# A change to a kernel

A Trainium2 kernel in Tile. Each change is traced through the code before it is run; then its result is given, and at the end why.

## The inputs

From the reference program:

~~~python
kernel_name = 'mk_gnn_preln_d1_gnn_r16_0e191d'
~~~

The reference program's inputs, by name, type and shape:

~~~text
x: float32 [3125, 768]
src: int32 [53125]
dst: int32 [53125]
L0_gnn_W1: float32 [768, 1024]
L0_gnn_a_src1: float32 [4, 256]
L0_gnn_a_dst1: float32 [4, 256]
L0_gnn_b1: float32 [1024]
L0_gnn_g1: float32 [1024]
L0_gnn_be1: float32 [1024]
L0_gnn_Wr1: float32 [768, 1024]
L0_gnn_br1: float32 [1024]
L0_gnn_W2: float32 [1024, 768]
L0_gnn_a_src2: float32 [1, 768]
L0_gnn_a_dst2: float32 [1, 768]
L0_gnn_b2: float32 [768]
L0_gnn_g2: float32 [768]
L0_gnn_be2: float32 [768]
L0_gnn_Wr2: float32 [1024, 768]
L0_gnn_br2: float32 [768]
~~~

## The kernel

This version passes the check below. Parts that the changes do not touch are left out, as marked.

~~~python
from contextlib import ExitStack
import concourse.bass as bass
import concourse.tile as tile
from concourse import mybir
from concourse.bass import ds
from concourse.masks import make_identity
from concourse._compat import with_exitstack
F32 = mybir.dt.float32
F32R = mybir.dt.float32r
BF16 = mybir.dt.bfloat16
F8 = mybir.dt.float8e4
I32 = mybir.dt.int32
I16 = mybir.dt.int16
AF = mybir.ActivationFunctionType
OP = mybir.AluOpType
AX = mybir.AxisListType
PSUM = bass.MemoryType.PSUM
DRAM = bass.MemoryType.DRAM
# ... lines 19 to 22 left out
SLOPE = 0.2
EPS = 1e-5
BIG = 1e30
J = 17
S = J * 128
# ... lines 28 to 30 left out
WIN = 640
FROM = [0, 5, 9, 13]
POS = [FROM[j % 4] + j // 4 for j in range(J)]
CLASSES = [(0, 5, 0), (5, 9, 1), (9, 13, 2), (13, 17, 3)]
HOT = 3264
@with_exitstack
def preln_gat2_kernel(
# ... lines 38 to 41 left out
    W2, a_src2, a_dst2, b2, g2, be2, Wr2, br2,
    out,
):
    pool = ctx.enter_context(tc.tile_pool(name="flag", bufs=1))
    flag = pool.tile([1, 1], I32, name="flag")
    in_order(tc, x, src, dst, W1, a_src1, a_dst1, b1, g1, be1, Wr1, br1,
             W2, a_src2, a_dst2, b2, g2, be2, Wr2, br2, out, flag)
    other = tc.nc.values_load(flag[0:1, 0:1], min_val=0, max_val=1)
    with tc.If(other > 0):
        any_order(tc, x, src, dst, W1, a_src1, a_dst1, b1, g1, be1, Wr1, br1,
                  W2, a_src2, a_dst2, b2, g2, be2, Wr2, br2, out)
@with_exitstack
def in_order(
# ... lines 55 to 58 left out
    W2, a_src2, a_dst2, b2, g2, be2, Wr2, br2,
    out, flag,
):
    nc = tc.nc
    N, D = x.shape
    E = src.shape[0]
    H, C1 = a_src1.shape
    HC = H * C1
    C2 = W2.shape[1]
    P = 128
    NB = -(-N // P)
    LAST = N - (NB - 1) * P
    Q = 125
    F = E // Q
# ... lines 73 to 79 stand in the diff
    NG = n_late // 2
    late_in = [late[2 * i:2 * i + 2] for i in range(NG)]
    late_in[-1] += late[2 * NG:]
    WIDE = 2 * P + LAST
    assert late[-1] == NB - 1 and n_late % 2 == 1
    JL = 4 * -(-LAST // 32)
    NQ = 4 * NB
    W = WIN + 64
    EV = -(-E // 32)
    assert F * Q == E and NQ <= 128 and N < CODE - 2 and (NB + 1) * P * CODE < 1 << 24
    assert HOT >= S + WIN + J * NB
# ... lines 91 to 94 left out
    def tiles_of(b):
        return J if b < NB - 1 else JL
    const = ctx.enter_context(tc.tile_pool(name="const", bufs=1))
    dram = ctx.enter_context(tc.tile_pool(name="dram", bufs=1, space=DRAM))
    table1 = dram.tile([N, HC], F32, name="table1")
    table2 = dram.tile([N, C2], F32, name="table2")
# ... lines 101 to 107 stand in the diff
    src16_d = dram.tile([NB * S], I16, name="src16_d")
    slo16_d = dram.tile([NB * S], I16, name="slo16_d")
    keep_d = dram.tile([H * NB, S + 2], BF16, name="keep_d")
    near_d = dram.tile([NB * S + 2], BF16, name="near_d")
    hot_d = dram.tile([NB, 128, HOT], F8, name="hot_d")
    parts_d = dram.tile([2, C2], F32, name="parts_d")
    ident = const.tile([128, 128], F32, name="ident")
    make_identity(nc, ident)
    ident_b = const.tile([128, 128], BF16, name="ident_b")
    nc.vector.tensor_copy(ident_b, ident)
    ones_r = const.tile([2, P], F32R, name="ones_r")
    nc.vector.tensor_scalar(ones_r, ident[0:2, :P], 0.0, 1.0, op0=OP.mult, op1=OP.add)
    eps = const.tile([128, 1], F32, name="eps")
    nc.vector.memset(eps, EPS)
    iota_i = const.tile([128, 128], I32, name="iota_i")
    nc.gpsimd.iota(iota_i, pattern=[[1, 128]], base=0, channel_multiplier=0)
    iota_f = const.tile([128, 128], F32, name="iota_f")
    nc.vector.tensor_copy(iota_f, iota_i)
    node_i = const.tile([128, 1], I32, name="node_i")
    nc.gpsimd.iota(node_i, pattern=[[0, 1]], base=0, channel_multiplier=1)
    node_f = const.tile([128, 1], F32, name="node_f")
    nc.vector.tensor_copy(node_f, node_i)
    view = const.tile([128, 1], I32, name="view")
    ahead_s = const.tile([128, 1], F32, name="ahead_s")
# ... lines 132 to 137 stand in the diff
    quarter_f = const.tile([128, 1], F32, name="quarter_f")
    nc.vector.tensor_copy(quarter_f, quarter_i)
    mine = const.tile([128, 4], BF16, name="mine")
    nc.vector.tensor_scalar(mine, iota_f[:, :4], quarter_f, None, op0=OP.is_equal)
    asad1 = const.tile([P, NB, 2 * H], F32, name="asad1")
    asad2 = const.tile([P, NB, 2], F32, name="asad2")
    for t in (asad1, asad2):
        nc.gpsimd.memset(t[:, NB - 1, :], 0.0)
    mark = const.tile([128, 1], F32, name="mark")
    flag_f = const.tile([1, 1], F32, name="flag_f")
    def bcast(vec, n, parts=P):
        return bass.AP(tensor=vec.tensor, offset=vec.offset, ap=[[0, parts], [1, n]])
# ... lines 150 to 163 left out
    def split_biases(pool):
        v = pool.tile([128, C2 // 128], F32, name="ball_v")
        nc.sync.dma_start(v, br2.rearrange("(p c) -> p c", p=128))
        u = pool.tile([128, C2 // 128], F32, name="ball_u")
        nc.sync.dma_start(u, be2.rearrange("(p c) -> p c", p=128))
        nc.vector.tensor_add(v, v, u)
        hi = pool.tile([128, C2 // 128], F32R, name="ball_hi")
        nc.vector.tensor_copy(hi, v)
        lo = pool.tile([128, C2 // 128], F32R, name="ball_lo")
        nc.vector.tensor_sub(lo, v, hi.bitcast(F32))
        for i, t in enumerate((hi, lo)):
# ... lines 175 to 179 left out
    def divided(pool, v, shape, name, by=P):
        t = pool.tile(shape, F32, name=name + "t")
        nc.vector.tensor_scalar(t, v, 1.0 / by, -0.5 + 0.5 / by, op0=OP.mult, op1=OP.add)
        ti = pool.tile(shape, I32, name=name + "i")
        nc.vector.tensor_copy(ti, t)
        q = pool.tile(shape, F32, name=name + "q")
        nc.vector.tensor_copy(q, ti)
        nc.vector.scalar_tensor_tensor(t, q, -float(by), v, op0=OP.mult, op1=OP.add)
        up = pool.tile(shape, F32, name=name + "u")
        nc.vector.tensor_scalar(up, t, float(by), None, op0=OP.is_ge)
        nc.vector.tensor_add(q, q, up)
        nc.vector.tensor_scalar(up, t, 0.0, None, op0=OP.is_lt)
        nc.vector.tensor_sub(q, q, up)
        nc.vector.scalar_tensor_tensor(t, q, -float(by), v, op0=OP.mult, op1=OP.add)
        return q, t
    def edge_list(ep, pe):
# ... lines 196 to 198 left out
        end = ep.tile([1, 1], I32, name="end")
# ... lines 200 to 212 left out
        own = ep.tile([Q, F], F32, name="own")
# ... lines 214 to 222 left out
        nc.gpsimd.dma_start(views_d, bass.AP(tensor=pk_d.tensor, offset=pk_d.offset, ap=[[32, EV], [1, W]]))
        yield
        cnt = ep.tile([Q, NQ + 3], F32, name="cnt")
        first = ep.tile([Q, 1], I32, name="first")
# ... lines 227 to 283 left out
        nc.vector.tensor_reduce(flag_f, bad, axis=AX.X, op=OP.max)
        nc.vector.tensor_copy(flag, flag_f)
        at = ep.tile([1, NQ], I32, name="at")
        nc.vector.tensor_scalar(at, over, 0.0, float(E - 1), op0=OP.max, op1=OP.min)
        low = ep.tile([1, NQ], I32, name="low")
        nc.vector.tensor_scalar(low, at, 31, None, op0=OP.bitwise_and)
        two = ep.tile([1, 2, NQ], F32, name="two")
        nc.vector.tensor_copy(two[:, 1], low)
        nc.vector.tensor_scalar(at, at, 5, None, op0=OP.logical_shift_right)
# ... lines 293 to 299 left out
    def windows(pe):
        with tc.tile_pool(name="cw", bufs=1, side="right", reuse_waits="tile") as ep:
            n = NQ
            w = ep.tile([n, W], I32, name="w_in")
            nc.gpsimd.indirect_dma_start(
                out=w, out_offset=None, in_=views_d[:, :],
                in_offset=bass.IndirectOffsetOnAxis(ap=view[:n, 0:1], axis=0))
# ... lines 307 to 356 left out
            for i, d in enumerate((rel16_d, src16_d, slo16_d)):
                for q in range(4):
                    e = WIN if q == 3 else 512
                    nc.sync.dma_start(d.rearrange("(b f) -> b f", f=S)[:, 512 * q:512 * q + e], r16[q::4, i, :e])
        with tc.tile_pool(name="wn", bufs=1, side="right", reuse_waits="tile") as ep:
            k16 = ep.tile([NB, S], I16, name="k16")
            nc.sync.dma_start(k16, rel16_d.rearrange("(b f) -> b f", f=S))
            s16 = ep.tile([NB, S], I16, name="s16")
            nc.sync.dma_start(s16, src16_d.rearrange("(b f) -> b f", f=S))
            for _ in range(3):
                yield
            for t, to in ((k16, rel_s), (s16, idx_s)):
                tf = ep.tile([NB, S], F32, tag="tf", name="tf")
# ... lines 370 to 374 left out
                for _ in range(3):
# ... lines 376 to 380 left out
            for o, e, j in CLASSES:
# ... lines 382 to 384 left out
            keep = ep.tile([NB, S + 2], BF16, tag="tf", name="keep")
            nc.vector.memset(keep, 0.0)
            nc.vector.tensor_tensor(keep[:, 1:S], k16[:, 1:], k16[:, :S - 1], OP.is_equal)
            for h in range(H):
                nc.sync.dma_start(keep_d[h * NB:(h + 1) * NB, :], keep)
            nc.sync.dma_start(near_d[:NB * S].rearrange("(b f) -> b f", f=S), keep[:, :S])
            nc.sync.dma_start(near_d[NB * S:], keep[:1, :2])
    def last_slots(pool, upto):
        nc.vector.tensor_scalar(upto, upto, -1.0, 0.0, op0=OP.add, op1=OP.max)
        nc.vector.tensor_scalar(upto, upto, float(S - 1), None, op0=OP.min)
# ... lines 395 to 404 stand in the diff
            q.dma_start(t[:, i, :], bcast(a, heads * cols, 128))
        return [t[:, i, :] for i in range(4)]
    def fold(abs_, w, nk, heads, cols, to):
        for h in range(heads):
            cs = slice(h * cols, (h + 1) * cols)
            for k in range(nk):
                for m in range(2):
                    nc.vector.scalar_tensor_tensor(abs_[2 + m][:, cs], w[:, k, cs], 1.0, abs_[m][:, cs],
# ... lines 413 to 415 left out
    def norm_steps(pool, z, n, apart=1):
        f = n // 2
        P = z.shape[0]
# ... lines 419 to 423 left out
        for _ in range(apart):
# ... lines 425 to 427 left out
        for _ in range(apart // 2 + 1):
            yield
        rstd = pool.tile([128, 1], F32, name="bn_rs")[:P]
        nc.vector.reciprocal(rstd, sd)
# ... lines 432 to 440 left out
    def window(pool, b):
        t = pool.tile([128, WIN], I16, name="near", bufs=3)
        for q in range(4):
            o = b * S + 512 * q
            nc.sync.dma_start(t[32 * q:32 * q + 32], rel16_d[o:o + WIN][None, :].to_broadcast([32, WIN]))
        return t
    def one_hot(pool, list_, n, name, bufs=3):
        oh = pool.tile([128, n], BF16, name=name, bufs=bufs)
        nc.vector.tensor_scalar(oh, list_, node_f, None, op0=OP.is_equal)
# ... lines 450 to 454 left out
    def own_products(heads, pp, oh, tabd_b, bufs=1):
        n = 6 * heads
        pd = pp.tile([128, 512], F32, name="pd", bufs=bufs)[:, :J * n]
# ... lines 458 to 463 left out
    def own_values(own, b, pd):
        nc.vector.tensor_reduce(own[:, :, :, b].rearrange("p j v -> p v j"), pd, axis=AX.X, op=OP.add)
    def source_values(heads, al, b, pp, nq, G, oh, tabs, ohh, pick):
        for j0 in range(0, J, G):
            n = min(G, J - j0)
            pq = pp.tile([128, 512], F32, name="pq", bufs=nq)
            q = pq[:, :n * heads * NB].rearrange("p (j h b) -> p j h b", h=heads, b=NB)
# ... lines 471 to 475 left out
            nc.vector.tensor_tensor(
                pick[:, j0:j0 + n], q,
                ohh[:, j0:j0 + n, None, :].to_broadcast([128, n, heads, NB]), OP.mult)
# ... lines 479 to 554 stand in the diff
            f = v.rearrange("p j b -> p (j b)")
            nc.vector.scalar_tensor_tensor(f, f, SLOPE, f, op0=OP.mult, op1=OP.max)
        def filled(n):
            for _ in range(n):
                next(fill, None)
        a_s, a_d = own[:, :, 0, :], own[:, :, 1, :]
        C = WIN // 128
        R = 4 * NB
        pen = sr.tile([R, WIN + 1], BF16, name="pen")
        for q in range(4):
            nc.sync.dma_start(pen[q * NB:(q + 1) * NB], bass.AP(
                tensor=near_d.tensor, offset=near_d.offset + 512 * q, ap=[[S, NB], [1, WIN + 1]]))
        nc.vector.tensor_scalar(pen, pen, -1.0, BIG, op0=OP.add, op1=OP.mult)
        xs = sr.tile([R, WIN], F32, name="xs")
        fw = sr.tile([R, WIN], F32, name="fw")
        bw = sr.tile([R, WIN], F32, name="bw")
        eo = sr.tile([128, J, NB], F32, name="eo")
        m = sr.tile([128, J, NB], F32, name="m")
        for c0 in range(0, C, 4):
            n = min(4, C - c0)
            pq = pp.tile([128, 512], F32, name="pq", bufs=3)
            for c in range(n):
                o = FROM[c] + c0 // 4
                nc.tensor.transpose(pq[:R, c * 128:(c + 1) * 128], wide[:, o:o + 4].rearrange("p j b -> p (j b)"), ident)
            nc.scalar.activation(xs[:, c0 * 128:(c0 + n) * 128], pq[:R, :n * 128], AF.Copy)
        filled(steps[0])
        nc.vector.tensor_add(eo, a_s, a_d)
        leaky(eo)
        nc.vector.tensor_add(al, al, a_d)
        leaky(al)
        nc.vector.tensor_tensor_scan(fw, pen[:, 0:WIN], xs, -BIG, op0=OP.add, op1=OP.max)
        nc.vector.tensor_tensor_scan(bw[:, ::-1], pen[:, 1:WIN + 1][:, ::-1], xs[:, ::-1], -BIG, op0=OP.add, op1=OP.max)
        nc.vector.tensor_max(fw, fw, bw)
        most, edge = [pp.tile([128, 512], F32, name="pq", bufs=3) for _ in range(2)]
        def back(t, o, c):
            nc.tensor.transpose(t[:, o:o + R], fw[:, c * 128:(c + 1) * 128], ident[:R, :R])
# ... lines 591 to 593 left out
        filled(steps[1])
        nc.vector.tensor_max(m, most[:, :J * NB].rearrange("p (j b) -> p j b", b=NB), a_s)
        nc.vector.tensor_max(m[:, 1:4], m[:, 1:4], edge[:, :3 * NB].rearrange("p (j b) -> p j b", b=NB))
        nc.vector.tensor_add(m, m, a_d)
        leaky(m)
        nc.vector.tensor_sub(al, al, m)
        nc.scalar.activation(share, al, AF.Exp)
        nc.vector.tensor_sub(eo, eo, m)
# ... lines 602 to 608 stand in the diff
        running = []
# ... lines 610 to 615 stand in the diff
            due += pace[k]
# ... lines 617 to 624 stand in the diff
            if heads == 1:
                at = pa[:r, 1, f:f + 3]
                v = gp.tile([P, 4], F32, name="v", bufs=2)[:r]
                nc.vector.tensor_scalar(v[:, 0:1], at[:, 1:2], 0.1, 2.0, op0=OP.is_lt, op1=OP.mult)
                nc.vector.tensor_scalar(v[:, 1:2], at[:, 1:2], 0.1, None, op0=OP.max)
                nc.vector.reciprocal(v[:, 1:2], v[:, 1:2])
                nc.vector.scalar_tensor_tensor(v[:, 2:3], at[:, 2:3], v[:, 1:2], v[:, 0:1], op0=OP.mult, op1=OP.add)
                nc.vector.tensor_scalar(v[:, 3:4], at[:, 0:1], v[:, 2:3], 1e-16, op0=OP.add, op1=OP.add)
# ... lines 633 to 647 stand in the diff
            w = gp.tile([128, heads, 64], F32, name="w", bufs=12 if heads == 1 else 11)[:, :, :hi - lo]
            if heads == 1:
                nc.vector.tensor_scalar(w[:, 0, :], iota_f[:, lo:hi], rel_s[:, c:c + 1], al[:, POS[j], 0, b:b + 1],
                                        op0=OP.is_equal, op1=OP.mult)
            else:
                oh = gp.tile([128, 64], F32, name="oh", bufs=4)[:, :hi - lo]
                nc.vector.tensor_scalar(oh, iota_f[:, lo:hi], rel_s[:, c:c + 1], None, op0=OP.is_equal)
                nc.vector.tensor_tensor(w, oh[:, None, :].to_broadcast([128, heads, hi - lo]),
                                        al[:, POS[j], :, b:b + 1].to_broadcast([128, heads, hi - lo]), OP.mult)
            return w
        with tc.manual_schedule(engines={PE, ACT, DVE}):
# ... lines 659 to 665 stand in the diff
                for k, js in enumerate(ROUNDS):
                    made, ends = [], []
                    for j in js:
                        if j >= tiles_of(b):
                            continue
                        g = gp.tile([128, width], F32, name="g", bufs=ahead)
                        nc.gpsimd.indirect_dma_start(
                            out=g, out_offset=None, in_=table[:, :],
                            in_offset=bass.IndirectOffsetOnAxis(ap=idx_s[:, b * J + j:b * J + j + 1], axis=0))
                        w = weights_of(b, j)
                        for i, q in enumerate(QUARTERS[j]):
                            if q <= last_q:
                                made.append((q, w[:, :, 32 * i:32 * i + 32], g))
                                if heads == 1:
# ... lines 680 to 689 stand in the diff
                            to = (o // f, q)
                            nc.tensor.matmul(pa[32 * q:32 * q + 32, o // f, o % f:o % f + n], w[:, o // cols, :],
                                             g[:, o:o + n], start=to not in opened, stop=False,
                                             skip_group_check=True)
                            opened.add(to)
                    for q, w, v in ends:
# ... lines 696 to 702 stand in the diff
                k = (k + 1) % len(ROUNDS)
    with tc.tile_pool(name="m1", bufs=1) as mp:
        al1 = mp.tile([128, J, H, NB], F32, name="al1")
        wa2 = mp.tile([128, NK2, 2], F32, name="wa2s")
        W1C = HC + 2 * H
        br1_c = by_chunk(br1, mp, NK2, "br1_c")
        with tc.tile_pool(name="h0", bufs=1) as hp, tc.tile_pool(name="pm1", bufs=1, space=PSUM) as pm1, \
                ExitStack() as right, tc.manual_schedule(engines={PE}):
            w1 = mp.tile([128, NK1, W1C], F32, tag="W", name="w1")
            ring = mp.tile([128, NK1 * HC // D, D], F32, tag="B", name="ring")
            AHEAD = NK1 * HC // D
            h0, groups, later_in = {}, [], {}
            so = right.enter_context(tc.tile_pool(name="so1", bufs=1, side="right"))
            own = so.tile([128, J, 2 * H, NB], F32, name="own")
            tabs = so.tile([P, 3, H, NB], BF16, name="tabs")
            cnt = so.tile([128, NB], F32, name="cnt")
            with tc.tile_pool(name="w1", bufs=1) as wp, tc.tile_pool(name="d1", bufs=2) as dp, \
                    tc.tile_pool(name="pd1", bufs=1, space=PSUM) as pp, \
# ... lines 721 to 742 left out
                def flip(b):
# ... lines 744 to 750 left out
                    else:
                        i = soon.index(b)
                        if i % GB == 0:
                            groups.append(hp.tile([128, NK1, GB * P], F32, name=f"h0g{i // GB}"))
# ... lines 755 to 767 left out
                C = W1C // 3
# ... lines 769 to 796 left out
                def fold_w2():
                    with tc.tile_pool(name="wf", bufs=2, side="right", reuse_waits="tile") as fp:
# ... lines 799 to 817 left out
                def own_lookups():
                    with tc.tile_pool(name="sd1", bufs=1, side="right", reuse_waits="tile") as sb:
# ... lines 820 to 824 left out
                        def table(b0, b1):
# ... lines 826 to 851 left out
                def beside():
                    with tc.tile_pool(name="fa", bufs=1, side="right", reuse_waits="tile") as ap:
# ... lines 854 to 856 left out
                    with tc.tile_pool(name="el", bufs=1, side="right", reuse_waits="tile") as ep:
# ... lines 858 to 869 left out
                for b in range(-2, NB + 1):
                    if b == -2:
                        nc.vector.memset(w1[:, :, 0:HC:C], 0.0)
                        for i in range(3):
                            cs = slice(i * C, min((i + 1) * C, HC))
# ... lines 875 to 885 left out
                    for i in range(3):
                        if b > 0:
                            next(products_, None)
                            next(products_, None)
                        if i < quota.get(b, 2 if b < 13 else 3):
                            next(work, None)
                wr1 = mp.tile([128, NK1, HC], F32, tag="B", name="wr1")
                for k in range(NK1):
                    nc.sync.dma_start(wr1[:, k, :], Wr1[k * 128:(k + 1) * 128, :])
                def early():
                    for gi in range(EARLY):
                        for m in range(NK2):
# ... lines 898 to 910 left out
                fill = early()
                split_biases(mp)
                for _ in products_:
                    pass
                for _ in range(6):
# ... lines 916 to 922 stand in the diff
                    pick = scr[:, :n].rearrange("p (j h b) -> p j h b", h=H, b=NB)
                    def ends_of_lists():
                        of_i = sb.tile([128, 128], I32, name="of_i")
                        nc.vector.tensor_scalar(of_i, iota_i, 5, None, op0=OP.logical_shift_right)
# ... lines 927 to 929 left out
                        nc.vector.tensor_scalar(tri, iota_f, node_f, None, op0=OP.is_ge)
                        yield
                        same = sb.tile([128, 128], F32, name="same")
# ... lines 933 to 935 left out
                        nc.vector.tensor_scalar(spot, of_f[:4], node_f[:4], None, op0=OP.is_equal)
# ... lines 937 to 939 left out
                        held_p = pp.tile([128, 512], F32, name="pq", bufs=4)
                        nc.tensor.matmul(held_p[:NB, :4], cnt, mine_f, start=True, stop=True)
                        held = sb.tile([NB, 4], F32, name="held")
# ... lines 943 to 949 left out
                                                    op0=OP.max)
                        yield
                        begin_p = pp.tile([128, 512], F32, name="pq", bufs=4)
                        nc.tensor.transpose(begin_p[:4, :NB], begin, ident[:NB, :NB])
# ... lines 954 to 959 stand in the diff
                        upto = sb.tile([128, NB], F32, name="upto")
                        nc.vector.tensor_copy(upto, upto_p[:, :NB])
                        yield
                        yield from last_slots(sb, upto)
                    slots = ends_of_lists()
                    for b in range(NB):
                        for _ in range(4 + b % 2):
                            next(fill, None)
                        t = sb.tile([128, S], I16, name="s", bufs=2)
                        nc.sync.dma_start(t, slo16_d[b * S:(b + 1) * S][None, :].to_broadcast([128, S]))
                        ohs = one_hot(sb, t, S, "ohs")
                        nc.gpsimd.dma_start(hot_d[b, :, :S], ohs)
                        ohh = sb.tile([128, J, NB], BF16, name="ohh", bufs=3)
                        nc.vector.tensor_tensor(
                            ohh, iota_f[:, None, :NB].to_broadcast([128, J, NB]),
                            hi_s[:, b * J:(b + 1) * J, None].to_broadcast([128, J, NB]), OP.is_equal)
                        nc.gpsimd.dma_start(hot_d[b, :, S + WIN:S + WIN + J * NB], ohh.rearrange("p j b -> p (j b)"))
                        source_values(H, al1, b, pp, 4, group_of(H), ohs, tabs, ohh, pick)
                        next(slots, None)
# ... lines 979 to 990 stand in the diff
                    n = cols_of(i)
                    t = loaded[i, k] = wp.tile([128, WIDE], F32, name="h0k", bufs=NK1 + 1)
                    nc.sync.dma_start(t[:, :n], h0T_d[i][:, k, :n])
            for k in range(NK1):
                load(0, k)
            b1_b = wp.tile([P, HC], F32, name="b1_b")
# ... lines 997 to 1004 stand in the diff
                    held = [b for g in late_in[:i] for b in g]
                    while len([b for b in held if b not in gone]) + len(members) > 4:
                        yield
                    for b in members:
                        made[b] = ep.tile([128, NK2, P], F32, name="r1l", bufs=4)
                    for m in range(NK2):
                        pm = pp.tile([128, 512], F32, name="pr", bufs=2)
                        for k in range(NK1):
                            nc.tensor.matmul(pm[:, :n], wr1[:, k, m * 128:(m + 1) * 128], loaded[i, k][:, :n],
                                             start=(k == 0), stop=(k == NK1 - 1))
                            if m == NK2 - 1:
                                load(i + 1, k)
                            if k == NK1 - 1:
                                for t, b in enumerate(members):
                                    r = rows_of(b)
                                    nc.scalar.activation(made[b][:, m, :r], pm[:, t * P:t * P + r], AF.Identity,
                                                         bias=br1_c[:, m:m + 1])
                                    if m == NK2 - 1:
                                        whole.add(b)
# ... lines 1024 to 1031 stand in the diff
                        next(more, None)
                    rt = made[b]
# ... lines 1034 to 1040 stand in the diff
                yield
                hT = ep.tile([128, NK2, P], F32, name="h1T")
                def flip(k0):
                    pt = pp.tile([128, 512], F32, name="p2", bufs=2).rearrange("p (k n) -> p k n", n=128)
                    for k in range(4):
                        nc.tensor.transpose(pt[:, k, :r], z[:, (k0 + k) * 128:(k0 + k + 1) * 128], ident[:r, :r])
                    return pt
                def turn(k0, pt):
                    for k in range(4):
                        nc.scalar.activation(hT[:, k0 + k, :r], pt[:, k, :r], AF.Relu,
                                             bias=be1_c[:, k0 + k:k0 + k + 1], scale=g1_c[:, k0 + k:k0 + k + 1])
                    nc.vector.tensor_add(hT[:, k0:k0 + 4, :r], hT[:, k0:k0 + 4, :r], rt[:, k0:k0 + 4, :r])
                halves = flip(0), flip(4)
                yield
                turn(0, halves[0])
                turn(4, halves[1])
                gone.add(b)
                nc.sync.dma_start(h1T_d[b][:, :, :r], hT[:, :, :r])
                yield
                row = ep.tile([P, C2], F32, name="row2")[:r]
                halves = [(0, 384), (384, R2 - 384)]
                pms = [pp.tile([128, 512], F32, name="p2", bufs=2)[:r] for _ in range(2)]
                for k in range(NK2):
                    for pm, (o, n) in zip(pms, halves):
                        nc.tensor.matmul(pm[:, :n], hT[:, k, :r], w2[:, k, o:o + n],
                                         start=(k == 0), stop=(k == NK2 - 1))
                    if k in (2, 5, 7):
                        yield
                for pm, (o, n) in zip(pms, halves):
                    nc.scalar.activation(row[:, o:o + 384], pm[:, :384], AF.Copy)
# ... lines 1071 to 1077 stand in the diff
        ends2 = mp.tile([128, J, NB, 3], F32, name="ends2")
        nc.vector.memset(ends2[:, :, :, 0:1], 1.0)
        ball_r = bias_rows(mp, "ball_r")
        FIRST = 2
        xrs = {}
        loaded = {}
        def load(b):
            if b < NB and b not in loaded:
                h1 = mp.tile([128, NK2, P], F32, name="h1", bufs=3)
                r = rows_of(b)
                nc.sync.dma_start(h1[:, :, :r], h1T_d[b][:, :, :r])
                xr = xrs[b] = mp.tile([128, C2], F32, name="xr", bufs=FIRST + 4)
                load_rows(nc.sync, xr, x, b)
                loaded[b] = h1, xr
        def residual(b, apart):
            h1, xr = loaded.pop(b)
            r = rows_of(b)
            pms = [pr.tile([P, 512], F32, name=f"pr{i}", bufs=2)[:r] for i in range(2)]
            for k in range(NK2):
                for i, pm in enumerate(pms):
# ... lines 1098 to 1100 left out
            for i, pm in enumerate(pms):
                nc.tensor.matmul(pm[:, :384], ones_r[:, :r], ball_r[:, i * 384:(i + 1) * 384], start=False, stop=True)
            for _ in range(apart):
                yield
            for i, pm in enumerate(pms):
                cs = slice(i * 384, (i + 1) * 384)
                nc.vector.tensor_add(xr[:r, cs], pm[:, :384], xr[:r, cs])
        def ahead_of(first, end, apart):
            load(first)
            load(first + 1)
            for b in range(first, end):
                load(b + 2)
                yield from residual(b, apart)
        wr2 = mp.tile([128, NK2, C2], F32, name="wr2")
        with tc.tile_pool(name="ps2", bufs=1, space=PSUM, reuse_waits="tile") as pp:
            fill = ahead_of(0, FIRST, 5)
            with tc.tile_pool(name="so2", bufs=1, side="right", reuse_waits="tile") as so, \
                    tc.manual_schedule(engines={PE}):
                own = so.tile([128, J, 2, NB], F32, name="own")
                wide = so.tile([128, J, NB], F32, name="wide")
                al = wide[:, :, None, :]
                with tc.tile_pool(name="sb2", bufs=2, side="right", reuse_waits="tile") as sb:
# ... lines 1123 to 1144 left out
                with tc.tile_pool(name="sr2", bufs=1, side="right", reuse_waits="tile") as sr:
# ... lines 1146 to 1148 left out
        more = ahead_of(FIRST, NB, 3)
        each = (NB - FIRST) * (NK2 + 3) / ((NB - 1.5) * len(ROUNDS))
        with tc.tile_pool(name="w3", bufs=1, reuse_waits="tile") as wp, tc.tile_pool(name="e2", bufs=2, reuse_waits="tile") as ep, \
                tc.tile_pool(name="g2", bufs=1, reuse_waits="tile") as gp, tc.tile_pool(name="pg2", bufs=1, space=PSUM, reuse_waits="tile") as pp:
# ... lines 1153 to 1174 left out
):
    nc = tc.nc
    N, D = x.shape
    E = src.shape[0]
    H, C1 = a_src1.shape
    HC = H * C1
    C2 = W2.shape[1]
    P = 125
    NB = N // P
    NT = E // P
    TB = 5
    KB = NT // TB
    CR = NT // TB
    assert NB * P == N and NT * P == E and KB * TB == NT and NB <= P and CR <= 128
    R1, R2 = HC + H, C2 + 4
    NK1, NK2 = D // 128, HC // 128
# ... lines 1191 to 1193 left out
    const = ctx.enter_context(tc.tile_pool(name="const", bufs=1))
    state = ctx.enter_context(tc.tile_pool(name="state", bufs=1))
    dram = ctx.enter_context(tc.tile_pool(name="dram", bufs=1, space=DRAM))
    table1 = dram.tile([N, R1], F32, name="table1")
# ... lines 1198 to 1207 left out
    iota_f = const.tile([P, P], F32, name="iota_f")
# ... lines 1209 to 1218 left out
    count = state.tile([1, 1], I32, name="count")
    def bcast(vec, n, parts=P):
        return bass.AP(tensor=vec.tensor, offset=vec.offset, ap=[[0, parts], [1, n]])
    def rows(t, b):
        return t[b * P:(b + 1) * P, :]
    def edges_prologue():
        with tc.tile_pool(name="ep", bufs=1) as ep, tc.tile_pool(name="epp", bufs=1, space=PSUM) as epp:
# ... lines 1226 to 1267 left out
            steps = ep.tile([NB, KB], F32, name="steps")
# ... lines 1269 to 1298 left out
            first = ep.tile([P, 1, NB], F32, name="first")
# ... lines 1300 to 1342 left out
    def dense(pool, psum, b, zT, nk, w, wa, wr, br_b, heads, cols, R, table, res_d):
# ... lines 1344 to 1346 left out
        pa = psum.tile([P, 2 * heads], F32, name="p_a", bufs=1)
# ... lines 1348 to 1364 left out
        for i in range(2):
            cs = slice(i * f, (i + 1) * f)
# ... lines 1367 to 1373 left out
    def attend(heads, cols, R, table):
# ... lines 1375 to 1381 left out
        with tc.tile_pool(name="gp", bufs=1) as gp, tc.tile_pool(name="lw", bufs=2) as lw, \
                tc.tile_pool(name="lp", bufs=1, space=PSUM) as lp:
            gs = [gp.tile([P, TB, R], F32, name=f"g{i}") for i in range(2)]
            def load(pipe, iv):
# ... lines 1386 to 1392 left out
                for j in range(TB):
                    nc.gpsimd.indirect_dma_start(
                        out=g[:, j, :], out_offset=None, in_=table[:, :],
                        in_offset=bass.IndirectOffsetOnAxis(ap=idx[:, j:j + 1], axis=0))
                return rel, idx
            def weigh(pipe, iv, loaded):
                rel, _ = loaded
# ... lines 1400 to 1405 left out
                pen = lw.tile([P, TB, P], F32, name="pen")
# ... lines 1407 to 1438 left out
                pq = lp.tile([P, TB, 2 * heads], F32, name="pq")
# ... lines 1440 to 1453 left out
            def add(pipe, iv, weighed):
# ... lines 1455 to 1458 left out
                pa = lp.tile([P, 2, 512], F32, name="pa")
# ... lines 1460 to 1476 left out
    with tc.tile_pool(name="w1", bufs=1) as wp, tc.tile_pool(name="d1", bufs=2) as dp:
# ... lines 1478 to 1482 left out
        with tc.tile_pool(name="wr1", bufs=1) as wrp, tc.tile_pool(name="pd1", bufs=1, space=PSUM) as pp:
# ... lines 1484 to 1496 left out
    w2p = ctx.enter_context(tc.tile_pool(name="w2", bufs=1))
    w2 = w2p.tile([128, NK2, C2], F32, name="w2")
# ... lines 1499 to 1501 left out
    with tc.tile_pool(name="wr2", bufs=1) as wp, tc.tile_pool(name="d2", bufs=2) as dp, \
            tc.tile_pool(name="pd2", bufs=1, space=PSUM) as pp:
# ... lines 1504 to 1510 left out
        wa2 = fold(wp, dp, ("z", "r1t"), w2, NK2, 1, C2, a_src2, a_dst2, "wa2")
# ... lines 1512 to 1516 left out
            rt = dp.tile([P, HC], F32, name="r1t")
# ... lines 1518 to 1526 left out
            nc.gpsimd.tensor_tensor(z, z, vecs["g1"], OP.mult)
# ... lines 1528 to 1532 left out
    with tc.tile_pool(name="v3", bufs=1) as wp, tc.tile_pool(name="d3", bufs=3) as dp:
# ... lines 1534 to 1558 left out
def kernel(**inputs):
# ... lines 1560 to 1566 left out
    for name in _INS:
        a = _np.ascontiguousarray(inputs[name])
        arrays[f"in_{name}_dram"] = a
        args.append(nc.dram_tensor(f"in_{name}_dram", a.shape, _mybir.dt.from_np(a.dtype), kind="ExternalInput").ap())
    for i, (shape, dtype) in enumerate(_OUTS):
        dt = _mybir.dt.from_np(_np.dtype(dtype))
        args.append(nc.dram_tensor(f"out_{i}_dram", shape, dt, kind="ExternalOutput").ap())
# ... lines 1574 to 1578 left out
~~~

## The check

Each version is built for the chip and then run in the instruction-level simulator with its race detector on. The run must end, and the outputs must be finite and agree with the reference within bounds. A version can fail by a data race, a semaphore race, a deadlock, NaN or inf, wrong values, a read of memory that it has not written, or a refusal by the build. The simulator fills memory that was never written with NaN and refuses most reads of bytes that still belong to an earlier tile. Tile gives a tile its slot at its first write; tiles of one tag take their slots in the order in which the code first writes them, while other ready work may be reordered; a deadlock over slots is found when the kernel is built. The race detector takes semaphore waits and drains, with what follows from them, as order. Queue order serves between TensorE's matmuls and transposes, except in the row-tile case below; on another engine it does not order a compute instruction's write after an earlier compute instruction's read, whatever the distance. It also counts as data races, when nothing orders them, two engines on one PSUM bank and 32-partition quadrant, reads included; two matmuls from different row tiles of one tiling mode into one bank and quadrant; and two Pool instructions in which different Q7 cores both read or both write the same 16 partitions, the cores being counted from each operand's start partition. A wait on an engine's compute instruction covers its earlier compute instructions. Most reads of SBUF or PSUM bytes last written under another tensor's name are refused, padding included.

## Change 1, to the kernel above

~~~diff
--- before.py
+++ after.py
@@ -73,7 +73,7 @@
     NK1, NK2 = D // 128, HC // 128
     R2 = C2 + 2
     GB = 4
-    EARLY = 4
+    EARLY = 3
     n_late = NB - EARLY * GB
     late = [b for b in range(NB) if (b + 1) * n_late // NB > b * n_late // NB]
     soon = [b for b in range(NB) if b not in late]
@@ -101,7 +101,7 @@
     h0T_d = dram.tile([NG, 128, NK1, WIDE], F32, name="h0T_d")
     r1T_d = dram.tile([NB, 128, NK2, P], F32, name="r1T_d")
     h1T_d = dram.tile([NB, 128, NK2, P], F32, name="h1T_d")
-    alo1_d = dram.tile([128 * NB * J, H + 1], F32, name="alo1_d")
+    alo1_d = dram.tile([128 * J, 2 * H * NB], F32, name="alo1_d")
     pk_d = dram.tile([EV * 32 + W], I32, name="pk_d")
     views_d = dram.tile([EV, W], I32, name="views_d")
     rel16_d = dram.tile([NB * S], I16, name="rel16_d")
@@ -132,6 +132,7 @@
     rel_s = const.tile([128, NB * J], F32, name="rel_s")
     idx_s = const.tile([128, NB * J], I32, name="idx_s")
     hi_s = const.tile([128, NB * J], F32, name="hi_s")
+    has = const.tile([128, 3, NB], F32, name="has")
     at_last = const.tile([128, NB], I32, name="at_last")
     quarter_i = const.tile([128, 1], I32, name="quarter_i")
     nc.vector.tensor_scalar(quarter_i, node_i, 5, None, op0=OP.logical_shift_right)
@@ -395,10 +396,14 @@
         yield
         j, p = divided(pool, upto, [128, NB], "ul", 128)
         yield
-        nc.vector.tensor_scalar(p, p, float(NB * J), None, op0=OP.mult)
-        nc.vector.tensor_add(p, p, j)
-        nc.vector.scalar_tensor_tensor(p, iota_f[:, :NB], float(J), p, op0=OP.mult, op1=OP.add)
-        nc.vector.tensor_copy(at_last, p)
+        nc.vector.scalar_tensor_tensor(p, p, float(J), j, op0=OP.mult, op1=OP.add)
+        q, r = divided(pool, j, [128, NB], "um", 4)
+        yield
+        nc.vector.scalar_tensor_tensor(p, q, -3.0, p, op0=OP.mult, op1=OP.add)
+        nc.vector.scalar_tensor_tensor(q, r, 3.0, p, op0=OP.mult, op1=OP.add)
+        nc.vector.tensor_scalar(r, r, 1.0, None, op0=OP.min)
+        nc.vector.tensor_add(q, q, r)
+        nc.vector.tensor_copy(at_last, q)
     def folded(tmp, heads, cols, a_s, a_d, q):
         t = tmp.tile([128, 4, heads * cols], F32, name="ab")
         for i, a in enumerate((a_s, a_d)):
@@ -479,76 +484,73 @@
         nc.vector.tensor_reduce(al[:, :, :, b], pick, axis=AX.X, op=OP.add)
     def group_of(heads):
         return min(512 // (heads * NB), 6)
-    def weights(heads, own, al, alo_d, sr, rows, pp, nq, fill, steps):
+    def rows_and_slots(heads, pp, tag, bufs):
         R, G = heads * NB, group_of(heads)
-        def fl(t):
-            return t.rearrange("p j h b -> p (j h b)")
-        xs, fw = rows[:R, :S], rows[:R, S:2 * S]
-        bw = sr.tile([R, S], F32, name="bw")
-        eo = sr.tile([128, J, heads, NB], F32, name="eo")
-        m = sr.tile([128, J, heads, NB], F32, name="m")
-        s = sr.tile([128, J, heads, NB], F32, name="s")
-        keep = sr.tile([R, S + 2], BF16, name="keep")
-        nc.sync.dma_start(keep, keep_d[:R, :])
-        pen = sr.tile([R, S + 2], BF16, name="pen")
-        nc.vector.tensor_scalar(pen, keep, -1.0, BIG, op0=OP.add, op1=OP.mult)
-        a_s, a_d = own[:, :, :heads, :], own[:, :, heads:, :]
-        def to_rows(t, n_fill):
+        def to_rows(t, xs):
             for j0 in range(0, J, 4):
                 n = min(4, J - j0)
-                pq = pp.tile([128, 512], F32, name="pq", bufs=nq)
+                pq = pp.tile([128, 512], F32, name=tag, bufs=bufs)
                 for j in range(n):
                     nc.tensor.transpose(pq[:R, j * 128:(j + 1) * 128],
                                         t[:, POS[j0 + j]].rearrange("p h b -> p (h b)"), ident)
                 nc.scalar.activation(xs[:, j0 * 128:(j0 + n) * 128], pq[:R, :n * 128], AF.Copy)
-            for _ in range(n_fill):
-                next(fill, None)
-        def to_slots(t, then, n_fill):
+                yield
+        def to_slots(t, then):
             for j0 in range(0, J, G):
                 n = min(G, J - j0)
-                pq = pp.tile([128, 512], F32, name="pq", bufs=nq)
+                pq = pp.tile([128, 512], F32, name=tag, bufs=bufs)
                 for j in range(n):
                     o = POS.index(j0 + j) * 128
                     nc.tensor.transpose(pq[:, j * R:(j + 1) * R], t[:, o:o + 128], ident[:R, :R])
                 then(slice(j0, j0 + n), pq[:, :n * R].rearrange("p (j h b) -> p j h b", h=heads, b=NB))
-            for _ in range(n_fill):
+                yield
+        return to_rows, to_slots
+    def weights(heads, own, al, alo, sr, xs, pp, nq, fill, steps):
+        R = heads * NB
+        def fl(t):
+            return t.rearrange("p j h b -> p (j h b)")
+        def leaky(t):
+            nc.vector.scalar_tensor_tensor(fl(t), fl(t), SLOPE, fl(t), op0=OP.mult, op1=OP.max)
+        def filled(n):
+            for _ in range(n):
                 next(fill, None)
-        to_rows(al, steps[0])
+        fw = sr.tile([R, S], F32, name="fw")
+        bw = sr.tile([R, S], F32, name="bw")
+        eo = sr.tile([128, J, heads, NB], F32, name="eo")
+        m = sr.tile([128, J, heads, NB], F32, name="m")
+        pen = sr.tile([R, S + 2], BF16, name="pen")
+        nc.sync.dma_start(pen, keep_d[:R, :])
+        nc.vector.tensor_scalar(pen, pen, -1.0, BIG, op0=OP.add, op1=OP.mult)
+        a_s, a_d = own[:, :, :heads, :], own[:, :, heads:, :]
+        to_rows, to_slots = rows_and_slots(heads, pp, "pq", nq)
+        for _ in to_rows(al, xs):
+            pass
+        filled(steps[0])
+        nc.vector.tensor_add(eo, a_s, a_d)
+        leaky(eo)
         nc.vector.tensor_tensor_scan(fw, pen[:, 0:S], xs, 0.0, op0=OP.add, op1=OP.max)
-        nc.vector.tensor_tensor_scan(bw[:, ::-1], pen[:, 1:S + 1][:, ::-1], xs[:, ::-1], 0.0,
+        nc.vector.tensor_tensor_scan(bw[:, ::-1], pen[:, 1:S + 1][:, ::-1], fw[:, ::-1], 0.0,
                                      op0=OP.add, op1=OP.max)
-        nc.vector.tensor_max(fw, fw, bw)
-        to_slots(fw, lambda js, p: nc.vector.tensor_max(m[:, js], p, a_s[:, js]), steps[1])
+        nc.vector.tensor_add(al, al, a_d)
+        leaky(al)
+        for _ in to_slots(bw, lambda js, p: nc.vector.tensor_max(m[:, js], p, a_s[:, js])):
+            pass
+        filled(steps[1])
         nc.vector.tensor_add(m, m, a_d)
-        nc.vector.scalar_tensor_tensor(fl(m), fl(m), SLOPE, fl(m), op0=OP.mult, op1=OP.max)
-        nc.vector.tensor_add(al, al, a_d)
-        nc.vector.scalar_tensor_tensor(fl(al), fl(al), SLOPE, fl(al), op0=OP.mult, op1=OP.max)
+        leaky(m)
         nc.vector.tensor_sub(al, al, m)
         nc.scalar.activation(al, al, AF.Exp)
-        nc.vector.tensor_add(eo, a_s, a_d)
-        nc.vector.scalar_tensor_tensor(fl(eo), fl(eo), SLOPE, fl(eo), op0=OP.mult, op1=OP.max)
         nc.vector.tensor_sub(eo, eo, m)
-        nc.scalar.activation(eo, eo, AF.Exp)
-        to_rows(al, steps[2])
-        nc.vector.tensor_tensor_scan(fw, keep[:, 0:S], xs, 0.0, op0=OP.mult, op1=OP.add)
-        nc.vector.tensor_tensor_scan(bw[:, ::-1], keep[:, 1:S + 1][:, ::-1], xs[:, ::-1], 0.0,
-                                     op0=OP.mult, op1=OP.add)
-        nc.vector.tensor_add(fw, fw, bw)
-        nc.vector.tensor_sub(fw, fw, xs)
-        to_slots(fw, lambda js, p: nc.vector.scalar_tensor_tensor(
-            s[:, js].rearrange("p j h b -> p (j h b)"), eo[:, js].rearrange("p j h b -> p (j h b)"), 2.0,
-            p.rearrange("p j h b -> p (j h b)"), op0=OP.mult, op1=OP.add), steps[3])
-        nc.vector.tensor_scalar(s, s, 1e-16, None, op0=OP.add)
-        nc.vector.reciprocal(s, s)
-        nc.vector.tensor_mul(al, al, s)
-        nc.vector.tensor_scalar(eo, eo, 2.0, None, op0=OP.mult)
-        alo = own.rearrange("p j v b -> p (j v b)")[:, :NB * J * (heads + 1)].rearrange(
-            "p (b j c) -> p b j c", j=J, c=heads + 1)
-        for o, e, j in CLASSES:
-            nc.vector.tensor_tensor(alo.rearrange("p b j c -> p j c b")[:, j::4, :heads, :], eo[:, o:e], s[:, o:e], OP.mult)
-        nc.scalar.activation(alo[:, :, :, heads], rel_s.rearrange("p (b j) -> p b j", j=J), AF.Copy)
-        nc.sync.dma_start(alo_d.rearrange("(p r) c -> p r c", p=128),
-                          alo.rearrange("p b j c -> p (b j) c"))
+        nc.scalar.activation(alo[:, :, :heads, :], eo, AF.Exp)
+    def totals(heads, al, alo, alo_d, keep, xs, pp, tag, bufs):
+        to_rows, to_slots = rows_and_slots(heads, pp, tag, bufs)
+        for i, _ in enumerate(to_rows(al, xs)):
+            if i % 2:
+                yield
+        nc.vector.tensor_tensor_scan(xs, keep, xs, 0.0, op0=OP.mult, op1=OP.add)
+        yield
+        yield from to_slots(xs, lambda js, p: nc.scalar.activation(alo[:, js, heads:, :], p, AF.Copy))
+        nc.sync.dma_start(alo_d.rearrange("(p r) c -> p r c", p=128), alo.rearrange("p j v b -> p j (v b)"))
     def shares(wide, own, share, ends, sr, pp, fill, steps):
         al = wide
         def leaky(v):
@@ -602,7 +604,7 @@
         nc.scalar.activation(eo, eo, AF.Exp)
         nc.vector.tensor_scalar(ends[:, :, :, 1], al, -1.0, None, op0=OP.is_ge)
         nc.vector.scalar_tensor_tensor(ends[:, :, :, 2], eo, 2.0, ends[:, :, :, 1], op0=OP.mult, op1=OP.mult)
-    def sums(heads, cols, table, al, alo_d, ahead, lag, gp, pp, end, more, pace):
+    def sums(heads, cols, table, al, alo_d, ahead, lag, gp, pp, end, more, pace, first=None):
         width = heads * cols
         f = width // 2
         n = min(cols, f)
@@ -610,6 +612,7 @@
         due = 0.0
         def step(k):
             nonlocal due
+            next(first or iter(()), None)
             for g in list(running):
                 if next(g, running) is running:
                     running.remove(g)
@@ -617,8 +620,8 @@
             while due >= 1.0:
                 due -= 1.0
                 next(more, None)
-        def finish(b, own, pa, ao):
-            for _ in range(lag):
+        def finish(b, own, pa):
+            for _ in range(3 if first and b == 0 else lag):
                 yield
             r = rows_of(b)
             share = None
@@ -633,15 +636,25 @@
                 nc.vector.reciprocal(v[:, 3:4], v[:, 3:4])
                 aw, share = v[:, 2:3], v[:, 3:4]
             else:
-                aw = gp.tile([P, heads], F32, name="aw", bufs=2)
-                iso = gp.tile([P, 1], F32, name="iso", bufs=2)
-                nc.vector.tensor_tensor(iso, ao[:, heads:], node_f, OP.not_equal)
-                nc.vector.tensor_scalar(aw, ao[:, :heads], iso, None, op0=OP.max)
+                v = gp.tile([P, 2, heads], F32, name="aw", bufs=3)[:r]
+                aw, share = v[:, 0], v[:, 1]
+                ao = asked.pop(b)[:r]
+                nc.vector.tensor_scalar(aw, ao[:, :heads, b], has[:r, 1, b:b + 1], has[:r, 2, b:b + 1],
+                                        op0=OP.mult, op1=OP.max)
+                nc.vector.scalar_tensor_tensor(share, ao[:, heads:, b], has[:r, 0, b:b + 1], aw, op0=OP.mult, op1=OP.add)
+                nc.vector.tensor_scalar(share, share, 1e-16, None, op0=OP.add)
+                nc.vector.reciprocal(share, share)
             z = gp.tile([P, width], F32, name="z", bufs=2)[:r]
             for o in range(0, width, n):
                 nc.vector.scalar_tensor_tensor(z[:, o:o + n], own[:r, o:o + n], aw[:r, o // cols:o // cols + 1],
                                                pa[:r, o // f, o % f:o % f + n], op0=OP.mult, op1=OP.add)
             yield from end(b, z, share)
+        asked = {}
+        def ask(b):
+            ao = asked[b] = gp.tile([128, 2 * heads, NB], F32, name="ao", bufs=3)
+            nc.gpsimd.indirect_dma_start(
+                out=ao.rearrange("p v b -> p (v b)"), out_offset=None, in_=alo_d[:, :],
+                in_offset=bass.IndirectOffsetOnAxis(ap=at_last[:, b:b + 1], axis=0))
         def weights_of(b, j):
             c = b * J + j
             lo, hi = 32 * QUARTERS[j][0], 32 * QUARTERS[j][-1] + 32
@@ -659,7 +672,6 @@
             for b in range(NB):
                 own = gp.tile([128, width], F32, name="own", bufs=3)
                 pa = pp.tile([P, 2, 512], F32, name="pa", bufs=2)
-                ao = gp.tile([128, heads + 1], F32, name="ao", bufs=3) if heads > 1 else None
                 count = 0
                 opened = set()
                 last_q = (rows_of(b) - 1) // 32
@@ -680,10 +692,10 @@
                                     ends.append((q, w[:, 0, 32 * i:32 * i + 32], alo_d[:, POS[j], b, :]))
                         if count == 6:
                             load_rows(nc.sync, own, table, b)
-                        if count == min(13, tiles_of(b) - 1) and heads > 1:
-                            nc.gpsimd.indirect_dma_start(
-                                out=ao, out_offset=None, in_=alo_d[:, :],
-                                in_offset=bass.IndirectOffsetOnAxis(ap=at_last[:, b:b + 1], axis=0))
+                        if heads > 1 and b == 1 and count == 11:
+                            ask(0)
+                        if heads > 1 and b and count == min(13, tiles_of(b) - 1):
+                            ask(b)
                         count += 1
                     for o in range(0, width, n):
                         for q, w, g in made:
@@ -696,7 +708,7 @@
                         nc.tensor.matmul(pa[32 * q:32 * q + 32, 1, f:f + 3], w, v, start=False, stop=False,
                                          skip_group_check=True)
                     step(k)
-                running.append(finish(b, own, pa, ao))
+                running.append(finish(b, own, pa))
             k = 0
             while running:
                 step(k)
@@ -916,7 +928,9 @@
                     next(fill)
                 for _ in work:
                     pass
-            scr = mp.tile([128, 2 * S], F32, tag="W", name="scr")
+            scr = mp.tile([128, S + J * 2 * H * NB], F32, tag="W", name="scr")
+            xs1 = scr[:H * NB, :S]
+            alo1 = scr[:, S:].rearrange("p (j v b) -> p j v b", j=J, b=NB)
             with tc.tile_pool(name="pq1", bufs=1, space=PSUM) as pp:
                 with tc.tile_pool(name="sb1", bufs=1) as sb:
                     n = J * H * NB
@@ -954,6 +968,9 @@
                         turned = sb.tile([4, NB], F32, name="turned")
                         nc.vector.tensor_copy(turned, begin_p[:4, :NB])
                         yield
+                        nc.vector.tensor_scalar(has[:, 0], cnt, 0.5, None, op0=OP.is_gt)
+                        nc.vector.tensor_scalar(has[:, 1], has[:, 0], 2.0, None, op0=OP.mult)
+                        nc.vector.tensor_scalar(has[:, 2], has[:, 0], -1.0, 1.0, op0=OP.mult, op1=OP.add)
                         upto_p = pp.tile([128, 512], F32, name="pq", bufs=4)
                         nc.tensor.matmul(upto_p[:, :NB], tri, cnt, start=True, stop=False)
                         nc.tensor.matmul(upto_p[:, :NB], spot, turned, start=False, stop=True)
@@ -979,12 +996,11 @@
                     for _ in slots:
                         pass
                 with tc.tile_pool(name="sr1", bufs=1) as sr:
-                    weights(H, own, al1, alo1_d, sr, scr, pp, 4, fill, (16, 14, 18, 22))
+                    weights(H, own, al1, alo1, sr, xs1, pp, 4, fill, (11, 15))
                 for _ in fill:
                     pass
         with tc.tile_pool(name="w2", bufs=1, reuse_waits="tile") as wp, tc.tile_pool(name="e1", bufs=2, reuse_waits="tile") as ep, \
                 tc.tile_pool(name="g1", bufs=1, reuse_waits="tile") as gp, tc.tile_pool(name="pg1", bufs=1, space=PSUM) as pp:
-            w2 = mp.tile([128, NK2, R2], F32, tag="W", name="w2")
             loaded, made, whole, gone = {}, {}, set(), set()
             def load(i, k):
                 if i < NG:
@@ -997,8 +1013,8 @@
             nc.sync.dma_start(b1_b, bcast(b1, HC))
             g1_c = by_chunk(g1, wp, NK2, "g1_c")
             be1_c = by_chunk(be1, wp, NK2, "be1_c")
-            for k in range(NK2):
-                nc.sync.dma_start(w2[:, k, :C2], W2[k * 128:(k + 1) * 128, :])
+            keep1 = wp.tile([H * NB, S], BF16, name="keep1")
+            nc.sync.dma_start(keep1, keep_d[:, :S])
             def later():
                 for i, members in enumerate(late_in):
                     n = cols_of(i)
@@ -1024,8 +1040,16 @@
                             if k % 2:
                                 yield
             more = later()
-            nc.vector.tensor_copy(w2[:, :, C2:], wa2)
-            def end1(b, z, _):
+            w2 = None
+            def first():
+                nonlocal w2
+                yield from totals(H, al1, alo1, alo1_d, keep1, xs1, pp, "p2", 2)
+                yield
+                w2 = mp.tile([128, NK2, R2], F32, tag="W", name="w2")
+                for k in range(NK2):
+                    nc.sync.dma_start(w2[:, k, :C2], W2[k * 128:(k + 1) * 128, :])
+                nc.vector.tensor_copy(w2[:, :, C2:], wa2)
+            def end1(b, z, share):
                 r = rows_of(b)
                 if b in late:
                     while b not in whole:
@@ -1034,7 +1058,10 @@
                 else:
                     rt = ep.tile([128, NK2, P], F32, name="r1t")
                     nc.sync.dma_start(rt[:, :, :r], r1T_d[b][:, :, :r])
-                nc.vector.tensor_add(z, z, b1_b[:r])
+                for h in range(H):
+                    cs = slice(h * C1, (h + 1) * C1)
+                    nc.vector.scalar_tensor_tensor(z[:, cs], z[:, cs], share[:, h:h + 1], b1_b[:r, cs],
+                                                   op0=OP.mult, op1=OP.add)
                 yield from norm_steps(ep, z, HC, 0)
                 mu, rstd = norm_steps.found
                 nc.vector.tensor_scalar(z, z, mu, rstd, op0=OP.subtract, op1=OP.mult)
@@ -1071,7 +1098,7 @@
                     if n > 384:
                         nc.vector.tensor_copy(asad2[:r, b, :], pm[:, 384:n])
                 store_rows(nc.sync, table2, b, row)
-            sums(H, C1, table1, al1, alo1_d, 15, 1, gp, pp, end1, more, (0, 0, 0.6, 1.7, 2.6))
+            sums(H, C1, table1, al1, alo1_d, 13, 1, gp, pp, end1, more, (0, 0, 0.9, 2.5, 3.8), first())
     with tc.tile_pool(name="m2", bufs=1, reuse_waits="tile") as mp, \
             tc.tile_pool(name="pr2", bufs=1, space=PSUM, reuse_waits="tile") as pr:
         al2 = mp.tile([128, J, 1, NB], F32, name="al2")
~~~

### Trace

1. The diff by hunk.
   - `EARLY` 4→3, so there are four more `late` blocks.
   - `alo1_d` becomes `[128*J, 2*H*NB]`.
   - New const tile `has`.
   - `last_slots` gives row numbers `p*J + POS[j]`.
   - `weights` is split: `rows_and_slots`, one backward scan over `fw`, and a new `totals` generator using PSUM tag `p2`.
   - `sums` takes `first`; `finish` gets a lag of 3 for b == 0; `ask` gathers `ao`.
   - `scr` widens and holds `xs1` and `alo1`.
   - `has` is written in `ends_of_lists`.
   - `w2` (tag `W`) is made inside `first()`, and `keep1` is added.
   - `end1` applies `share`.
   - The call passes 13 buffers for `g`, a new pace and `first()`.

2. `last_slots`. FROM = 0, 5, 9, 13 equals 4r + min(r, 1), and POS[j] = q + FROM[r] with j = 4q + r. The code makes pJ + j, subtracts 3q (pJ + q + r), adds 3r, then min(r, 1), giving pJ + POS[j]. In `divided`, by = 4 gives j/4 − 0.375, which rounds to q for r = 0..3. `alo_d.rearrange("(p r) c -> p r c", p=128)` puts slot (p, POS[j]) on that row. The largest row is 127·17 + 16 = 2175 of 2176. This closes.

3. Are the scans equivalent? `fw` holds the running maximum of each segment. `bw` reads `fw` reversed with `pen[:, 1:S+1]`; at a segment's last slot the penalty is −1e30, so the state restarts at the segment's full maximum and carries backward. `keep[:, S]` is 0 from the memset, so the initial 0.0 is penalised too. In `totals`, one forward scan gives the total at the last slot, which is the slot `at_last` names. `al` is changed only after `to_rows` copied it. This closes.

4. Denominator. For nodes with edges, `aw` = max(2eo, 0), and `share` = 1/(total + 2eo + 1e-16). Without edges, `aw` = 1, total·0 + 1 = 1, so z = own. The former normalised form gives the same values. The pointer scalars are F32 and every operand starts at partition 0. This closes.

5. Space and writers of `scr`. `end1` has two halves of 4 chunks, so NK2 = 8 and HC = 1024. `ident[:R, :R]` needs H·NB ≤ 128, so `alo1` takes at most 17·2·128 = 4352 floats and `scr` at most 6528. `w2` takes 8·770 = 6160 in the same slot, so growth is at most about 1.5 KiB, while `g` gives back 2·1024·4 = 8 KiB against 4.25 KiB for `keep1` and under 4 KiB for `ao`. `alo1` is written by the Exp (first heads) and by `totals` (the rest) before its DMA. No unwritten read appears.

6. Is `w2` set before `end1` needs it? `pace` has 5 entries indexed by k, and five rounds are taken here (the `ROUNDS` line is left out; `pace` bounds it at 5). `totals` yields twice in `to_rows` (i = 1, 3), once after the scan, and with three slot groups three times; step 7 issues the `alo_d` DMA and yields; step 8 makes `w2`. `finish(0)` yields at steps 6, 7, 8 and proceeds at step 9. `w2` is therefore set. Its slot waits for the `alo_d` DMA, whose producers are earlier on PE and ACT, so no cycle lies there. `ask(0)` sits in block 1 at count 11; the exact round is in a left-out line.

7. Does the longer lag of block 0 disturb the two `p2` buffers? Let F be the step in which `end1` does `halves = flip(0), flip(4)`. The printed yields after it are:
   - F: two `p2` tiles, then `yield`.
   - F+1: `turn` twice, DMA, `yield`.
   - F+2: `pms = [pp.tile([128, 512], F32, name="p2", bufs=2)[:r] for _ in range(2)]`, matmuls k = 0..2, `yield`.
   - F+3: k = 3..5, `yield`.
   - F+4: k = 6, 7, `yield`.
   - F+5: `nc.scalar.activation(row[:, o:o + 384], pm[:, :384], AF.Copy)` and the `asad2` copy free both buffers.
   Both buffers are thus held from F+2 to F+5.

8. Before the change, `finish(0)` was appended after step 5, lagged at 6 and started at 7. `finish(1)` was appended after step 10, lagged at 11 and started at 12. The gap is 5, so block 1's flips fall at F+5, and `running` handles block 0 first, so its evacuation precedes them. The old spacing fits exactly.

9. After the change, block 0 starts at step 9 because of `for _ in range(3 if first and b == 0 else lag):`, while block 1 still starts at 12. The gap is 3. Any hidden yields in `norm_steps` apply to both blocks alike, so block 1 flips at block 0's F+3. In that step block 0 first issues k = 3..5 and yields; then block 1's `flip(0)` asks for a `p2` tile while both are held by block 0's `pms`.

10. Can the work slide past this? The freeing copies need k = 6, 7, which the code writes one step later, after block 1's transposes on PE. The loop stands inside `with tc.manual_schedule(engines={PE, ACT, DVE})`, so PE keeps the written order. The Trainium skill's TensorE page likewise has matmuls start and complete in program order; a transpose is a matmul there. Block 1's transpose waits for a `p2` release, the release waits for block 0's k = 6, 7 matmuls, and those stand behind the transpose. This is a cycle.

11. Does a different round count avoid it? `pace[k]` limits the rounds to 5, so the new gap is at most 3. A gap of 2 puts block 1's flips at F+2, again after block 0 took both buffers. Neither `b in late` (its loop has no yield) nor `first` (finished with `p2` by step 7) moves block 1 later.

12. Remaining places. `asked`, `own` (3 buffers) and `pa` (2) are read by `finish(0)` at step 9, before block 2 needs `pa`. The third group of `later` has 3 members and at most one earlier block may remain; late blocks are spread out, so nothing sticks there.

13. Weighing: values, addresses and space hold. The slot cycle on `p2` between blocks 0 and 1 is fixed by the written PE order, so it should be met on every schedule, already at the build. The forecast is a deadlock.

Verdict before the run: it deadlocks (chance of passing: 8 in 100).

### Result

The version deadlocked.

~~~text
DeadlockException: Deadlock detected!
Tile own_6006 (needed by I-6089, InstDMACopy from kernel.py::157) is waiting for a slot of tag 'own' (without tag= or offset=, a tile's tag is its name) of pool 'g1' (bufs=3); all of that tag's slots are held by own_4998, own_5374, own_5692.
Tile r1t_6775 (needed by I-6776, InstDMACopy from kernel.py::1060) is waiting for a slot of tag 'r1t' (without tag= or offset=, a tile's tag is its name) of pool 'e1' (bufs=2); all of that tag's slots are held by r1t_5502, r1t_6130.
Tile h0k_6195 (needed by I-6196, InstDMACopy from kernel.py::1009) is waiting for a slot of tag 'h0k' (without tag= or offset=, a tile's tag is its name) of pool 'w2' (bufs=7); all of that tag's slots are held by h0k_5153, h0k_5156, h0k_5159, h0k_5162, h0k_5165, h0k_5168, h0k_6192.
Tile p2_5291 (needed by I-5292, InstMatmult from kernel.py::1073) is waiting for a slot of tag 'p2' (without tag= or offset=, a tile's tag is its name) of pool 'pg1' (bufs=2); all of that tag's slots are held by p2_5224, p2_5225.
Tile g_5531 (needed by I-5534, InstDMACopy from kernel.py::684) is waiting for a slot of tag 'g' (without tag= or offset=, a tile's tag is its name) of pool 'g1' (bufs=13); all of that tag's slots are held by g_5307, g_5315, g_5323, g_5376, g_5384, g_5392, g_5400, g_5437, g_5445, g_5453, g_5462, g_5515, g_5523.
Tile ao_6221 (needed by I-6224, InstDMACopy from kernel.py::655) is waiting for a slot of tag 'ao' (without tag= or offset=, a tile's tag is its name) of pool 'g1' (bufs=3); all of that tag's slots are held by ao_5264, ao_5588, ao_5902.
If the tiles on a line above must be live at the same time, raise bufs= for their tag or give some of them another tag.
  line 1601, in kernel: with _tile.TileContext(nc) as tc:
~~~

## Trying a fix

Steps 7 to 10 found it: p2_5224 and p2_5225 are block 0's `pms`, and p2_5291 is block 1's flip, three steps after block 0's instead of five. The repair tried restores that spacing for every pair, by giving every block the lag of 3.

~~~diff
--- before.py
+++ after.py
@@ -622,5 +622,5 @@
                 next(more, None)
         def finish(b, own, pa):
-            for _ in range(3 if first and b == 0 else lag):
+            for _ in range(3 if first else lag):
                 yield
             r = rows_of(b)
~~~

Starts move to steps 9, 14, 19, so each flip meets the previous block's evacuation in the same step, written before it. Block b's `pa` and `own` are still read at step 5b + 9, before block b + 2 writes `pa` ahead of step 5b + 11. Earlier blocks are in `gone` before the next `end1` starts, so `later` cannot stick. No space is added. The remaining risk is a race or a wrong value that the deadlock hid. Chance of passing: 77 in 100.

The patched version passed the check.

The pass confirms that one lag for every block removes the cycle and that no second fault was hidden. The patch cures it, though the patched version was not run on a chip. It gives up the short lag of the blocks after block 0, whose epilogues start two steps later. The step numbers rest on five rounds a block, taken from `pace` while the `ROUNDS` line is left out, so they are likely only. That earlier blocks are in `gone` before the next `end1` starts rests also on the left-out lines of `norm_steps`, which may hold further yields.

## Why change 1 failed

Two orders decide: tiles of one tag are first written in the order of the code, and PE keeps written order inside `tc.manual_schedule(engines={PE, ACT, DVE})`. Two `p2` buffers therefore serve successive blocks when one's copies are written before the next one's flips. Before the change the lag of 1 for every block kept a full block of rounds between starts, and `running` served the older block first.

On a chip. The build stops while the instructions are being ordered, so no program exists and nothing reaches a chip.

The trace in hindsight. Steps 7 to 10 decided it, and they hold: both buffers taken for the longest hold, and a shortened gap that puts the next flip inside it. The build settled the doubt about sliding past it, and the pass of the patched version bears out the same reading. Step 12's "third group" is wrong: `late_in[-1] += late[2 * NG:]` puts the three members in the last group, and with NB = 25 and `n_late` = 13, NG is 6. Step 6's five rounds rest on a left-out line, and its "three slot groups" is wrong: with H = 4 and NB = 25 `group_of` gives 5, and J = 17 makes four groups. With four groups the `alo_d` DMA comes at step 8 and `w2` at step 9, still ahead of `finish(0)` in that step, since `step` advances `first` before `running`. Step 9 takes the hidden yields of `norm_steps` as equal for both blocks, which the shared call supports. The values and addresses of steps 2 to 4 were first run in the patched version, which passed.

To carry over. When a change shifts one of several interleaved generators that share the buffers of one tag under a manual schedule, lay out the steps in which each takes and frees the buffers. Check that no generator asks for a buffer while an earlier one holds them all and the instructions that free them are written only later.
